# A change to a kernel

A Trainium2 kernel in Tile for eight cores. Each change is traced through the code before it is run; then its result is given, and at the end why.

## The reference

~~~python
import numpy as np
import jax
import jax.numpy as jnp
def _softmax(x, axis=-1):
    return jax.nn.softmax(x, axis=axis)
def _gelu(x):
    return jax.nn.gelu(x, approximate=True)
def _silu(x):
    return jax.nn.silu(x)
def _sigmoid(x):
    return jax.nn.sigmoid(x)
def _layernorm(x, axis=-1, eps=1e-05):
    m = jnp.mean(x, axis=axis, keepdims=True)
    v = jnp.var(x, axis=axis, keepdims=True)
    return (x - m) / jnp.sqrt(v + eps)
def _scatter_add(tgt, idx, src, axis=0):
    return tgt.at[idx].add(src)
def _segment_sum(src, seg, n):
    return jax.ops.segment_sum(src, seg, n)
kernel_name = 'mk_seq_postln_d1_jaxref_r8_bc5ac0'
def setup_float32(seed: int=0):
    np.random.seed(seed)
    _w = jnp.asarray
    def _L0_attn_setup():
        import jax, jax.numpy as jnp
        import numpy as np
        B, S, E, H = (2, 256, 512, 32)
        D = E // H
        ROPE_BASE = 10000.0
        MASK_VAL = -66504.0
        def _rope(x, cos, sin):
            x1, x2 = jnp.split(x, 2, axis=-1)
            return jnp.concatenate([x1 * cos - x2 * sin, x2 * cos + x1 * sin], axis=-1)
        key = jax.random.key(0)
        k1, k2, k3, k4, k5 = jax.random.split(key, 5)
        return {'hidden_states': jax.random.normal(k1, (B, S, E), dtype=jnp.float32), 'qkv_w': jax.random.normal(k2, (E, 3 * E), dtype=jnp.float32) * 0.02, 'qkv_b': jax.random.normal(k3, (3 * E,), dtype=jnp.float32) * 0.02, 'out_w': jax.random.normal(k4, (E, E), dtype=jnp.float32) * 0.02, 'out_b': jax.random.normal(k5, (E,), dtype=jnp.float32) * 0.02}
    _L0_attn_in = _L0_attn_setup()
    def _L0_ffn_setup():
        import jax, jax.numpy as jnp
        import numpy as np
        NUM_EXPERTS = 8
        RANK = 32
        ALPHA = 16.0
        TOP_K = 2
        TEMPERATURE = 1.0
        GAMMA = 0.5
        SOFT_TOPK_TEMP = 0.5
        N_GRAM = 2
        EPS = 1e-06
        key = jax.random.key(0)
        ks = jax.random.split(key, 6)
        d_in, d_out = (512, 512)
        Bsz, T = (4, 256)
        x = jax.random.normal(ks[0], (Bsz, T, d_in), dtype=jnp.float32)
        W = jax.random.normal(ks[1], (d_out, d_in), dtype=jnp.float32) / np.sqrt(d_in)
        b = jax.random.normal(ks[2], (d_out,), dtype=jnp.float32) * 0.01
        A = jax.random.normal(ks[3], (d_in, RANK), dtype=jnp.float32) / np.sqrt(d_in)
        Bmat = jax.random.normal(ks[4], (RANK, d_out), dtype=jnp.float32) * 0.01
        LiMEs = jax.random.normal(ks[5], (NUM_EXPERTS, RANK), dtype=jnp.float32) * 0.1
        return {'x': x, 'W': W, 'b': b, 'A': A, 'Bmat': Bmat, 'LiMEs': LiMEs}
    _L0_ffn_in = _L0_ffn_setup()
    _d = {'L0_attn_hidden_states': _L0_attn_in['hidden_states'], 'L0_attn_qkv_w': _L0_attn_in['qkv_w'], 'L0_attn_qkv_b': _L0_attn_in['qkv_b'], 'L0_attn_out_w': _L0_attn_in['out_w'], 'L0_attn_out_b': _L0_attn_in['out_b'], 'L0_ffn_W': _L0_ffn_in['W'], 'L0_ffn_b': _L0_ffn_in['b'], 'L0_ffn_A': _L0_ffn_in['A'], 'L0_ffn_Bmat': _L0_ffn_in['Bmat'], 'L0_ffn_LiMEs': _L0_ffn_in['LiMEs']}
    _x0 = _d['L0_attn_hidden_states']
    _d['L0_attn_hidden_states'] = jax.random.normal(jax.random.fold_in(jax.random.key(0), 1), (2, 1024, 512), dtype=_x0.dtype)
    del _x0
    return _d
def reference_float32(L0_attn_hidden_states, L0_attn_qkv_w, L0_attn_qkv_b, L0_attn_out_w, L0_attn_out_b, L0_ffn_W, L0_ffn_b, L0_ffn_A, L0_ffn_Bmat, L0_ffn_LiMEs):
    def _L0_attn_ref(hidden_states, qkv_w, qkv_b, out_w, out_b):
        import jax, jax.numpy as jnp
        import numpy as np
        B, S, E, H = (2, 256, 512, 32)
        D = E // H
        ROPE_BASE = 10000.0
        MASK_VAL = -66504.0
        def _rope(x, cos, sin):
            x1, x2 = jnp.split(x, 2, axis=-1)
            return jnp.concatenate([x1 * cos - x2 * sin, x2 * cos + x1 * sin], axis=-1)
        b, s, e = hidden_states.shape
        qkv = hidden_states @ qkv_w + qkv_b
        q, k, v = jnp.split(qkv, 3, axis=-1)
        q = q.reshape(b, s, H, D)
        k = k.reshape(b, s, H, D)
        v = v.reshape(b, s, H, D)
        half = D // 2
        inv_freq = 1.0 / ROPE_BASE ** (jnp.arange(0, half, dtype=jnp.float32) / half)
        ang = jnp.arange(s, dtype=jnp.float32)[:, None] * inv_freq[None, :]
        cos = jnp.cos(ang)[None, :, None, :]
        sin = jnp.sin(ang)[None, :, None, :]
        q = _rope(q, cos, sin)
        k = _rope(k, cos, sin)
        scale = 1.0 / jnp.sqrt(jnp.asarray(D, dtype=hidden_states.dtype))
        scores = jnp.einsum('bqhd,bkhd->bhqk', q, k) * scale
        causal = jnp.tril(jnp.ones((s, s), dtype=scores.dtype))
        scores = scores + (1.0 - causal) * MASK_VAL
        probs = jax.nn.softmax(scores, axis=-1)
        ctx = jnp.einsum('bhqk,bkhd->bqhd', probs, v).reshape(b, s, e)
        return ctx @ out_w + out_b
    def _L0_ffn_ref(x, W, b, A, Bmat, LiMEs):
        import jax, jax.numpy as jnp
        import numpy as np
        NUM_EXPERTS = 8
        RANK = 32
        ALPHA = 16.0
        TOP_K = 2
        TEMPERATURE = 1.0
        GAMMA = 0.5
        SOFT_TOPK_TEMP = 0.5
        N_GRAM = 2
        EPS = 1e-06
        Bsz, T, d_in = x.shape
        E = LiMEs.shape[0]
        scaling = ALPHA / RANK
        H = jnp.einsum('btd,od->bto', x, W) + b
        z = jnp.einsum('btd,dr->btr', x, A)
        anchors = jnp.arange(N_GRAM - 1, T, N_GRAM)
        H_slice = H[:, anchors, :E]
        delta_slice = jnp.einsum('bar,er->bae', z[:, anchors], LiMEs)
        H_scale = jnp.maximum(jnp.max(jnp.abs(H_slice)), EPS)
        d_scale = jnp.maximum(jnp.max(jnp.abs(delta_slice)), EPS)
        logits = ((1.0 - GAMMA) * (H_slice / H_scale) + GAMMA * (delta_slice / d_scale)) / TEMPERATURE
        probs = jax.nn.softmax(logits, axis=-1)
        topk_vals, _ = jax.lax.top_k(probs, TOP_K)
        thresh = topk_vals[..., -1:]
        mask = jax.nn.sigmoid((probs - thresh) / SOFT_TOPK_TEMP)
        weights = probs * mask
        weights = weights / (jnp.sum(weights, axis=-1, keepdims=True) + 1e-09)
        weights_full = jnp.repeat(weights, N_GRAM, axis=1)
        p_mix = jnp.einsum('bte,er->btr', weights_full, LiMEs)
        delta = jnp.einsum('btr,ro->bto', z * p_mix, Bmat) * scaling
        return H + delta
    x = L0_attn_hidden_states
    x = _layernorm(x + _L0_attn_ref(x, L0_attn_qkv_w, L0_attn_qkv_b, L0_attn_out_w, L0_attn_out_b), axis=-1)
    x = _layernorm(x + _L0_ffn_ref(x, L0_ffn_W, L0_ffn_b, L0_ffn_A, L0_ffn_Bmat, L0_ffn_LiMEs), axis=-1)
    return x
_drawn_inputs = setup_float32
def setup_float32(seed=0):
    import zlib
    import numpy as np
    out = dict(_drawn_inputs(seed))
    spreads = {}
    factors = {'L0_attn_qkv_w': 3.565,
     'L0_attn_qkv_b': 6.16,
     'L0_attn_out_w': 3.141,
     'L0_attn_out_b': 2.971,
     'L0_ffn_b': 8.0,
     'L0_ffn_A': 8.0,
     'L0_ffn_Bmat': 8.0,
     'L0_ffn_LiMEs': 8.0}
    for name, (base, spread) in spreads.items():
        noise = np.random.default_rng([zlib.crc32(name.encode()), seed]).standard_normal(out[name].shape)
        drawn = base * np.exp(spread * noise) if base else spread * noise
        out[name] = jnp.asarray(drawn.astype(out[name].dtype))
    for name, factor in factors.items():
        out[name] = (out[name] * factor).astype(out[name].dtype)
    return out
def setup_inputs():
    return {k: jnp.asarray(v).astype(jnp.bfloat16) for k, v in setup_float32(0).items()}
def reference(**inputs):
    out = reference_float32(**{k: v.astype(jnp.float32) for k, v in inputs.items()})
    return jax.tree.map(lambda v: v.astype(jnp.bfloat16), out)
~~~

## The kernel

This version passes the check below. Parts that the changes do not touch are left out, as marked.

~~~python
import numpy as np
import ml_dtypes
from concourse import mybir, bass
from concourse.libnrt import PhysicalAddress, logical_to_physical_core_id, get_dma_mask_from_physical
from concourse.bass import RemoteDMATransfer, Dst
AF = mybir.ActivationFunctionType
ALU = mybir.AluOpType
AX = mybir.AxisListType
ET = mybir.EngineType
BF = mybir.dt.bfloat16
# ... lines 11 to 17 stand in the diff
    return np.ascontiguousarray(a).astype(ml_dtypes.bfloat16)
def rope_tables():
    f = 1.0 / 10000.0 ** (np.arange(8, dtype=np.float32) / 8.0)
    ang = np.arange(S, dtype=np.float32)[None, :] * f[:, None]
    c, s = np.cos(ang), np.sin(ang)
    cos, sin = np.concatenate([c, c], axis=0), np.concatenate([-s, s], axis=0)
    return np.stack([np.tile(cos, (8, 1)), np.tile(sin, (8, 1))], axis=1)
def swap_matrix():
# ... lines 26 to 30 left out
def units_of(piece):
    us = []
    b = 4 * piece
    def unit(pair, segs):
        us.append([(slot, off, 2 * pair + slot, quad, kt, q0, n) for off, quad, kt, q0, n in segs for slot in (0, 1)])
    combos = [(0, 0), (1, 0), (0, 1), (1, 1)]
    if piece == 0:
        for segs in ([(0, 0, 0, 256), (256, 1, 128, 128)], [(0, 0, 256, 256), (256, 1, 256, 256)], [(0, 2, 256, 256), (256, 3, 384, 128)]):
            for pair, quad in combos:
                unit(pair, [(off, quad, kt, q0, n) for off, kt, q0, n in segs])
    else:
        for kt in range(b + 1):
            for pair, quad in combos:
                unit(pair, [(0, quad, kt, 0, 512)])
        for pair, quad in combos:
            unit(pair, [(0, quad, b + 1, 128, 384), (384, quad, b + 3, 384, 128)])
        for pair in (0, 1):
            unit(pair, [(0, 0, b + 2, 256, 256), (256, 1, b + 2, 256, 256)])
    return us
class Kernel:
    def __init__(self, tc, ins, outs):
        self.tc, self.nc, self.ins, self.outs = tc, tc.nc, ins, outs
    def run(self):
        tc, nc, ins = self.tc, self.nc, self.ins
        x = ins["L0_attn_hidden_states"]
        wqkv, bqkv = ins["L0_attn_qkv_w"], ins["L0_attn_qkv_b"]
# ... lines 57 to 59 left out
        V, G, P, T = nc.vector, nc.gpsimd, nc.scalar, nc.tensor
        with tc.sbuf_pool(name="const", bufs=1) as cp, \
                tc.sbuf_pool(name="work", bufs=2) as wp, \
                tc.psum_pool(name="ps_s", bufs=2) as ps_s, \
                tc.psum_pool(name="ps_acc", bufs=1) as ps_acc, \
                tc.psum_pool(name="ps_m", bufs=1) as ps_m:
            def sb(shape, dt, name):
                return cp.tile(shape, dt, name=name)
            flip = [0, True]
            def misc(dt=F32):
                flip[0] ^= 1
                tag = "yb" if flip[0] and flip[1] else "misc"
                return ps_m.tile([128, 512 if dt == F32 else 1024], dt, name=tag, tag=tag)
            ctxr = [sb([128, 4, 128], BF, f"ctxr{p}") for p in range(2)]
            mxr = sb([1, 8, 2], F32, "mxr")
            allout = sb([128, 8, 2, 512], BF, "allout")
            xt = [sb([128, 4, 512], BF, f"xt{h}") for h in range(2)]
            swap_d = nc.inline_tensor(np_bf16(swap_matrix()), name="swap_d")
            rope_d = nc.inline_tensor(np_bf16(rope_tables()), name="rope_d")
            qm_d = nc.inline_tensor(quad_masks(), name="qm_d")
            swap = sb([128, 128], BF, "swap")
            rope = [sb([128, 2, 512], BF, f"rope{h}") for h in range(2)]
            qm = sb([128, 2], F32, "qm")
# ... lines 83 to 95 stand in the diff
            nc.sync.dma_start(out=wq[:, :, 2, :], in_=wqkv[:, bass.ds(gs * 128 + 1024, 128)].rearrange("(c p) n -> p c n", p=128))
            nc.sync.dma_start(out=xt[1][:], in_=xrt[1])
            nc.sync.dma_start(out=rope[1][:], in_=rope_d[:, :, 512:1024])
            wo_s = sb([128, 4, 512], BF, "wo_s")
            nc.sync.dma_start(out=wo_s[:], in_=wo.rearrange("(c p) n -> p c n", p=128))
            w_s = sb([128, 4, 512], BF, "w_s")
            nc.sync.dma_start(out=w_s[:], in_=W.rearrange("(c p) n -> p c n", p=128))
            xres = sb([128, 2, 512], BF, "xres")
            for p in range(2):
                xp = x[0, bass.ds(gs * 128 + p * 512, 128), :].rearrange("(m two) e -> m two e", two=2)
                for two in range(2):
                    nc.sync.dma_start(out=xres[64 * two:64 * two + 64, p, :], in_=xp[:, two, :])
            a_s = sb([128, 4, R], BF, "a_s")
            nc.sync.dma_start(out=a_s[:], in_=A.rearrange("(c p) n -> p c n", p=128))
            bm_s = sb([R, 512], BF, "bm_s")
            nc.sync.dma_start(out=bm_s[:], in_=Bm[:, :])
            li_s = sb([NX, R], BF, "li_s")
            nc.sync.dma_start(out=li_s[:], in_=Li[:, :])
            rows = sb([1, 2, 512], BF, "rows")
            nc.sync.dma_start(out=rows[:, 0, :], in_=bo.rearrange("(o n) -> o n", o=1))
            nc.sync.dma_start(out=rows[:, 1, :], in_=bW.rearrange("(o n) -> o n", o=1))
            zeros = sb([128, 512], BF, "zeros")
            V.memset(zeros[:], 0.0)
            ident = sb([128, 128], BF, "ident")
            G.memset(ident[:], 1.0)
            G.affine_select(out=ident[:], in_=ident[:], pattern=[[1, 128]], compare_op=ALU.is_equal, fill=0.0, base=0, channel_multiplier=-1)
            ones = sb([1, 128], BF, "ones")
            V.memset(ones[:], 1.0)
            onesf = sb([1, 128], F32, "onesf")
            V.memset(onesf[:], 1.0)
            vq = sb([128, 8, 8, 17], BF, "vq")
            G.memset(vq[:], 1.0)
# ... lines 128 to 131 left out
            P.preload_act_table_set("natural_log_exp_and_others")
            wps = misc()
            for _ in range(8):
                T.matmul(wps[:], lhsT=zeros[:, 0:128], rhs=zeros[:], start=True, stop=True)
            bcol = sb([128, 2], F32, "bcol")
            bvb = sb([128, 128], F32, "bvb")
            def biases():
                ps = misc()
                for k in range(2):
                    T.matmul(ps[:, k:k + 1], lhsT=brow[:, k, :], rhs=ones[:, 0:1], start=True, stop=True)
                T.matmul(ps[:, 128:256], lhsT=ones[:], rhs=brow[:, 2, :], start=True, stop=True)
                V.tensor_copy(bcol[:], ps[:, 0:2])
                V.tensor_copy(bvb[:], ps[:, 128:256])
# ... lines 145 to 162 stand in the diff
                            P.activation(d["tb"][:, 0:n], d["ps"][:, 0:n], AF.Identity, bias=bcol[:, k:k + 1])
# ... lines 164 to 287 stand in the diff
            b16 = sb([128, 16], F32, "b16")
            identf = sb([128, 128], F32, "identf")
            def wcentre(o):
                st = wp.tile([128, 6], F32, name="bn", tag="bn")
                V.bn_stats(st[:], w_s[:, o, :])
                mv = wp.tile([128, 2], F32, name="mvw", tag="mvw")
                V.bn_aggr(mv[:], st[:])
                V.tensor_scalar(out=w_s[:, o, :], in0=w_s[:, o, :], scalar1=mv[:, 0:1], scalar2=None, op0=ALU.subtract)
            def wtrans(c):
                ps = misc(BF)
# ... lines 298 to 329 stand in the diff
            hd = sb([128, 16], F32, "hd")
            epsb = [sb([128, 1], F32, f"epsb{p}") for p in range(2)]
            banks = {}
            def ffn(p):
                d = {}
                def alloc():
                    if p == 0:
                        flip[1] = False
                        d["y"] = ps_m.tile([128, 512], F32, name="y0", tag="yb")[:]
                    else:
                        d["y"] = ps_s.tile([128, 2, 512], F32, name="st", tag="st")[:, 0, :]
                        t2 = ps_s.tile([128, 2, 512], F32, name="st", tag="st")
                        d["yT"], d["hz"] = t2[:, 0, :], t2[:, 1, :]
                    ybank[p] = d["y"]
                    T.matmul(d["y"], lhsT=ones[:], rhs=rows[:, 0, :], start=True, stop=False, skip_group_check=True)
                    if p == 1:
                        T.matmul(d["yT"], lhsT=zeros[:, 0:128], rhs=zeros[:], start=True, stop=False, skip_group_check=True)
                def resid():
                    T.matmul(d["y"], lhsT=ident[:], rhs=xres[:, p, :], start=False, stop=False, skip_group_check=True)
                    for c in range(4 * p):
                        T.matmul(d["yT"][:, c * 128:(c + 1) * 128], lhsT=rows[:, 0, c * 128:(c + 1) * 128], rhs=ones[:], start=False, stop=False, skip_group_check=True)
                        T.matmul(d["yT"][:, c * 128:(c + 1) * 128], lhsT=xres[:, p, c * 128:(c + 1) * 128], rhs=ident[:], start=False, stop=False, skip_group_check=True)
                def ymm(s):
                    T.matmul(d["y"], lhsT=ctxr[p][:, s, :], rhs=wo_s[:, s, :], start=False, stop=s == 3, skip_group_check=True)
                def stats():
                    st = wp.tile([128, 6], F32, name="bn", tag="bn")
                    V.bn_stats(st[:], d["y"])
                    d["mv"] = wp.tile([128, 2], F32, name="mva", tag="mva")
                    V.bn_aggr(d["mv"][:], st[:])
                    d["ve"] = wp.tile([128, 1], F32, name="ve", tag="ve")
                    V.tensor_scalar(out=d["ve"][:], in0=d["mv"][:, 1:2], scalar1=1e-5, scalar2=None, op0=ALU.add)
                    V.tensor_scalar(out=epsb[p][:], in0=d["ve"][:], scalar1=1e-5, scalar2=None, op0=ALU.mult)
                def yTmm(c):
                    for s in range(4):
                        T.matmul(d["yT"][:, c * 128:(c + 1) * 128], lhsT=wo_s[:, s, c * 128:(c + 1) * 128], rhs=ctxr[p][:, s, :], start=False, stop=s == 3, skip_group_check=True)
                def rstd():
                    d["rstd"] = sb([128, 1], F32, f"rstd{p}")
                    P.activation(d["rstd"][:], d["mv"][:, 1:2], AF.Ln, bias=eps[:])
                    P.activation(d["rstd"][:], d["rstd"][:], AF.Exp, scale=-0.5)
                def ybf():
                    d["yb"] = wp.tile([128, 512], BF, name="yb_", tag="yb_", bufs=1)
                    V.tensor_copy(d["yb"][:], d["y"])
                def ytr():
                    d["yT"] = misc(BF)
                    for c in range(4):
                        T.transpose(d["yT"][:, c * 128:(c + 1) * 128], d["yb"][:, c * 128:(c + 1) * 128], ident[:])
                    V.tensor_copy(yTs[p][:].rearrange("p c n -> p (c n)"), d["yT"][:, 0:512])
                def ycopy():
                    yv = yTs[p][:].rearrange("p c n -> p (c n)")
                    P.copy(yv[:, 0:256], d["yT"][:, 0:256])
                    V.tensor_copy(yv[:, 256:512], d["yT"][:, 256:512])
                def anchors():
                    if p == 0:
                        d["hz"] = misc()[:]
                    for c in range(4):
                        T.matmul(d["hz"][64 * p:64 * p + 64, 256:272], lhsT=yTs[p][:, c, 64:128], rhs=w16[:, c, :], start=c == 0, stop=c == 3)
                def heads():
# ... lines 387 to 389 left out
                        V.tensor_copy(rsa[:], d["rstd"][64:128, :])
# ... lines 391 to 393 left out
                def zmm():
# ... lines 395 to 397 left out
                def hmm(c):
                    T.matmul(d["y"], lhsT=yTs[p][:, c, :], rhs=WT[:, c, :], start=False, stop=False, skip_group_check=True)
                def bias():
# ... lines 401 to 406 left out
                def bias2():
# ... lines 408 to 417 left out
                ps = ps_m.tile([128, 512], F32, name="misc", tag="misc")
# ... lines 419 to 422 left out
            def routing():
                ps = ps_m.tile([128, 512], F32, name="misc", tag="misc")
# ... lines 425 to 439 left out
                V.reciprocal(rs[:], s2[:])
                dd = sb([128, 8], F32, "dd")
                V.tensor_scalar(out=dd[:], in0=e[:, 0:8], scalar1=e[:, 9:10], scalar2=rs[:], op0=ALU.subtract, op1=ALU.mult)
                P.activation(dd[:], dd[:], AF.Exp, scale=-4.0)
                V.tensor_scalar(out=dd[:], in0=dd[:], scalar1=1.0, scalar2=None, op0=ALU.add)
                V.reciprocal(dd[:], dd[:])
                wgt = sb([128, 8], F32, "wgt")
                sw = sb([128, 1], F32, "sw")
                V.scalar_tensor_tensor(out=wgt[:], in0=dd[:], scalar=1.0, in1=e[:, 0:8], op0=ALU.mult, op1=ALU.mult, accum_out=sw[:])
                V.scalar_tensor_tensor(out=sw[:], in0=s2[:], scalar=0.5e-9, in1=sw[:], op0=ALU.mult, op1=ALU.add)
                V.reciprocal(sw[:], sw[:])
                wb = sb([128, 8], BF, "wb")
                V.tensor_scalar(out=wb[:], in0=wgt[:], scalar1=sw[:], scalar2=None, op0=ALU.mult)
                ps = ps_m.tile([128, 1024], BF, name="misc", tag="misc")
                T.transpose(ps[0:8, 0:128], wb[:], ident[:])
                wT = sb([8, 128], BF, "wT")
                V.tensor_copy(wT[:], ps[0:8, 0:128])
                ps = ps_m.tile([128, 512], F32, name="misc", tag="misc")
                T.matmul(ps[0:R, 0:128], lhsT=li_s[:], rhs=wT[:], start=True, stop=True)
                zp = sb([R, 2, 2, 64], BF, "zp")
                for p in range(2):
                    V.tensor_tensor(out=zp[:, p], in0=ps[0:R, 64 * p:64 * p + 64].unsqueeze(1).to_broadcast([R, 2, 64]),
                                    in1=zT[:, 128 * p:128 * p + 128].rearrange("p (two m) -> p two m", two=2), op=ALU.mult)
                return zp
            def ln2(zp):
                mvs, rst = [], []
                for p in range(2):
                    T.matmul(ybank[p], lhsT=zp[:, p].rearrange("p two m -> p (two m)"), rhs=bm_s[:], start=False, stop=True, skip_group_check=True)
                for p in range(2):
                    y = ybank[p]
                    st = wp.tile([128, 6], F32, name="bn", tag="bn")
                    V.bn_stats(st[:], y)
                    mv = wp.tile([128, 2], F32, name="mvb", tag="mvb")
                    V.bn_aggr(mv[:], st[:])
                    r2 = sb([128, 1], F32, f"r2{p}")
                    P.activation(r2[:], mv[:, 1:2], AF.Ln, bias=epsb[p][:])
                    P.activation(r2[:], r2[:], AF.Exp, scale=-0.5)
                    mvs.append(mv)
                    rst.append(r2)
                for p in range(2):
                    nmr = sb([128, 1], F32, f"nmr{p}")
                    V.tensor_scalar(out=nmr[:], in0=mvs[p][:, 0:1], scalar1=rst[p][:], scalar2=-1.0, op0=ALU.mult, op1=ALU.mult)
                    P.activation(outt[:, p, 0:256], ybank[p][:, 0:256], AF.Identity, bias=nmr[:], scale=rst[p][:])
                    V.tensor_scalar(out=outt[:, p, 256:512], in0=ybank[p][:, 256:512], scalar1=rst[p][:], scalar2=nmr[:], op0=ALU.mult, op1=ALU.add)
            groups = [list(range(8))]
            with tc.collective(replica_groups=groups, shared_outs=[ctxr[0][:], ctxr[1][:], mxr[:], allout[:]], sems=5) as cc:
# ... lines 486 to 488 left out
                def exchange(p):
                    for arm in tc.SwitchCoreId([ET.Pool], n=128):
                        base, me = arm.logical - arm.logical % 8, arm.logical % 8
                        tr = []
                        for r in range(4):
                            ph = logical_to_physical_core_id(base + me // 4 * 4 + r, 0, trn_type="TRN2")
                            pa = PhysicalAddress.from_phys(ph)
                            m = get_dma_mask_from_physical(arm.pa.phys, ph) & (0x1111 << r)
                            assert bin(m).count("1") == 4
# ... lines 498 to 544 stand in the diff
                for s in range(4):
                    f1.ymm(s)
                for c in range(4):
                    f1.yTmm(c)
                f1.stats()
                f1.rstd()
                f1.ycopy()
                f1.anchors()
                f1.heads()
                local_max()
                cc.remote_dma_broadcast_einops(mxr[:], mx2[:], remote_sem=sm, repeat="R p f -> S p R f")
                f1.zmm()
                for c in range(4):
                    f1.hmm(c)
                f1.bias()
                f1.bias2()
                cc.wait_inc(sm, 16, acquire=[mxr[:]])
                ln2(routing())
                o = self.outs[0].rearrange("b (h r m two) e -> two m b r h e", h=2, r=4, two=2)
                for arm in tc.SwitchCoreId([ET.Pool, ET.SP, ET.Activation], n=128):
                    base, me = arm.logical - arm.logical % 8, arm.logical % 8
                    ph = logical_to_physical_core_id(base, 0, trn_type="TRN2")
# ... lines 567 to 572 left out
                    if me == 0:
                        for p in range(2):
                            cc.wait_inc(sg[p], 64, acquire=[allout[:, :, p, :]])
                            for k in range(4):
                                b, two = k // 2, k % 2
                                (nc.sync if k % 2 else nc.scalar).dma_start(out=o[two, :, b, :, p], in_=allout[64 * two:64 * two + 64, 4 * b:4 * b + 4, p, :])
# ... lines 579 to 581 left out
~~~

## The check

Each version is built for the chip and then run in the instruction-level simulator with its race detector on. The run must end, and the outputs must be finite and agree with the reference within bounds. A version can fail by a data race, a semaphore race, a deadlock, NaN or inf, wrong values, a read of memory that it has not written, or a refusal by the build. The simulator fills memory that was never written with NaN and refuses most reads of bytes that still belong to an earlier tile. Tile gives a tile its slot at its first write; tiles of one tag take their slots in the order in which the code first writes them, while other ready work may be reordered; a deadlock over slots is found when the kernel is built.

## Change 1, to the kernel above

~~~diff
--- before.py
+++ after.py
@@ -11,7 +11,6 @@
 F32 = mybir.dt.float32
 S, E, D = 1024, 512, 16
 R, NX = 32, 8
-LAG = 3
 def input_shard_spec():
     return {"L0_attn_hidden_states": ("core_a", None, None)}
 def np_bf16(a):
@@ -83,13 +82,13 @@
             wq = sb([128, 4, 3, 128], BF, "wq")
             brow = sb([1, 3, 128], BF, "brow")
             xrt = x[0].rearrange("(h t p) e -> h p t e", h=2, p=128)
-            nc.sync.dma_start(out=xt[0][:, 0:2], in_=xrt[0][:, 0:2])
+            for i in range(2):
+                nc.sync.dma_start(out=xt[0][:, 2 * i:2 * i + 2], in_=xrt[0][:, 2 * i:2 * i + 2])
             g = nc.scalar.partition_id() % 4
+            nc.scalar.dma_start(out=brow[:], in_=bqkv.rearrange("(o k n) -> o k n", o=1, k=3)[:, :, bass.ds(g * 128, 128)])
             for k in (1, 0):
                 nc.scalar.dma_start(out=wq[:, :, k, :], in_=wqkv[:, bass.ds(g * 128 + k * 512, 128)].rearrange("(c p) n -> p c n", p=128))
-            nc.scalar.dma_start(out=brow[:], in_=bqkv.rearrange("(o k n) -> o k n", o=1, k=3)[:, :, bass.ds(g * 128, 128)])
             nc.sync.dma_start(out=swap[:], in_=swap_d[:, :])
-            nc.sync.dma_start(out=xt[0][:, 2:4], in_=xrt[0][:, 2:4])
             nc.sync.dma_start(out=rope[0][:], in_=rope_d[:, :, 0:512])
             nc.sync.dma_start(out=qm[:], in_=qm_d[:, :])
             gs = nc.sync.partition_id() % 4
@@ -145,18 +144,26 @@
             xT = [sb([128, 4, 512], BF, f"xT{h}") for h in range(2)]
             QT = [sb([128, 512], BF, f"QT{h}") for h in range(2)]
             KQ = [[sb([128, 512], BF, f"KQ{q}{h}") for h in range(2)] for q in range(2)]
+            def xpose0():
+                ps = ps_s.tile([128, 2, 2, 4, 128], BF, name="st", tag="st")
+                for i in range(2):
+                    for t in range(2):
+                        for c in range(4):
+                            T.transpose(ps[:, i, t, c, :], xt[0][:, 2 * i + t, c * 128:(c + 1) * 128], ident[:])
+                    V.tensor_copy(xT[0][:, :, i * 256:(i + 1) * 256].rearrange("p c (t n) -> p t c n", t=2), ps[:, i])
             def xpose(h, t):
                 ps = misc(BF)
                 for c in range(4):
                     T.transpose(ps[:, c * 128:(c + 1) * 128], xt[h][:, t, c * 128:(c + 1) * 128], ident[:])
                 V.tensor_copy(xT[h][:, :, t * 128:(t + 1) * 128], ps[:, 0:512].rearrange("p (c n) -> p c n", c=4))
-            def proj(h, k, lo, n, act):
+            def proj(h, k, lo, n, ps, act):
                 d = {}
                 cs = slice(lo, lo + n)
-                def mm(c):
-                    if c == 0:
-                        d["ps"] = misc()
-                    T.matmul(d["ps"][:, 0:n], lhsT=wq[:, c, k, :], rhs=xT[h][:, c, cs], start=c == 0, stop=c == 3)
+                def mm(*chunks):
+                    if "ps" not in d:
+                        d["ps"] = ps()
+                    for c in chunks:
+                        T.matmul(d["ps"][:, 0:n], lhsT=wq[:, c, k, :], rhs=xT[h][:, c, cs], start=c == 0, stop=c == 3)
                     if c == 3:
                         d["tb"] = wp.tile([128, 512], BF, name="tb", tag="tb", bufs=3)
                         if act:
@@ -164,124 +171,89 @@
                         else:
                             V.tensor_scalar(out=d["tb"][:, 0:n], in0=d["ps"][:, 0:n], scalar1=bcol[:, k:k + 1], scalar2=None, op0=ALU.add)
                 def rot():
-                    ps = misc()
-                    T.matmul(ps[:, 0:n], lhsT=swap[:], rhs=d["tb"][:, 0:n], start=True, stop=True)
-                    tc_ = wp.tile([128, 512], BF, name="tc_", tag="tc_", bufs=3)
-                    V.tensor_tensor(out=tc_[:, 0:n], in0=d["tb"][:, 0:n], in1=rope[h][:, 0, cs], op=ALU.mult)
-                    ts = wp.tile([128, 512], BF, name="ts", tag="ts", bufs=3)
-                    V.tensor_tensor(out=ts[:, 0:n], in0=ps[:, 0:n], in1=rope[h][:, 1, cs], op=ALU.mult)
+                    d["sw"] = misc()
+                    T.matmul(d["sw"][:, 0:n], lhsT=swap[:], rhs=d["tb"][:, 0:n], start=True, stop=True)
+                    d["tc"] = wp.tile([128, 512], BF, name="tc_", tag="tc_", bufs=3)
+                    V.tensor_tensor(out=d["tc"][:, 0:n], in0=d["tb"][:, 0:n], in1=rope[h][:, 0, cs], op=ALU.mult)
+                def sin(q):
+                    d["ts", q] = ts = wp.tile([128, 512], BF, name="ts", tag="ts", bufs=4)
                     if k == 0:
-                        V.tensor_tensor(out=QT[h][:, cs], in0=tc_[:, 0:n], in1=ts[:, 0:n], op=ALU.add)
+                        V.tensor_tensor(out=ts[:, 0:n], in0=d["sw"][:, 0:n], in1=rope[h][:, 1, cs], op=ALU.mult)
                     else:
-                        V.tensor_tensor(out=tc_[:, 0:n], in0=tc_[:, 0:n], in1=ts[:, 0:n], op=ALU.add)
-                        for q in range(2):
-                            V.tensor_scalar(out=KQ[q][h][:, cs], in0=tc_[:, 0:n], scalar1=qm[:, q:q + 1], scalar2=None, op0=ALU.mult)
-                w = n / 512 * 0.26
-                return [(w, lambda c=c: mm(c)) for c in range(4)], (w, rot)
-            def vproj(h, t0, nt):
-                d = {}
-                def vt(t):
-                    if t == t0:
-                        d["ps"] = misc()
-                    ps = d["ps"]
+                        V.scalar_tensor_tensor(out=ts[:, 0:n], in0=d["sw"][:, 0:n], scalar=qm[:, q:q + 1], in1=rope[h][:, 1, cs], op0=ALU.mult, op1=ALU.mult)
+                def out(q):
+                    ts = d["ts", q]
+                    if k == 0:
+                        V.tensor_tensor(out=QT[h][:, cs], in0=d["tc"][:, 0:n], in1=ts[:, 0:n], op=ALU.add)
+                    else:
+                        V.scalar_tensor_tensor(out=KQ[q][h][:, cs], in0=d["tc"][:, 0:n], scalar=qm[:, q:q + 1], in1=ts[:, 0:n], op0=ALU.mult, op1=ALU.add)
+                return mm, rot, sin, out
+            def rope_pair(K, Q):
+                K[2](0)
+                Q[2](0)
+                K[3](0)
+                Q[3](0)
+                K[2](1)
+                K[3](1)
+            def vproj(h, t0):
+                ps = misc()
+                for t in (t0, t0 + 1):
                     for c in range(4):
-                        T.matmul(ps[:, t * 128:(t + 1) * 128], lhsT=xT[h][:, c, t * 128:(t + 1) * 128], rhs=wq[:, c, 2, :], start=c == 0, stop=c == 3)
-                    if t == t0 + nt - 1:
-                        V.tensor_tensor(out=vq[:, 4 * h + t0:4 * h + t0 + nt, :, 0:16], in0=ps[:, t0 * 128:(t + 1) * 128].rearrange("p (t n d) -> p t n d", t=nt, d=16),
-                                        in1=bvb[:].rearrange("p (n d) -> p n d", d=16).unsqueeze(1).to_broadcast([128, nt, 8, 16]), op=ALU.add)
-                return [(0.27, lambda t=t: vt(t)) for t in range(t0, t0 + nt)]
-            GAP = (None, None)
-            bg = []
-            credit = [0.0]
-            def add(*items, label=None):
-                for it in items:
-                    it = it if isinstance(it, list) else [it]
-                    bg.extend((c, f, None) for c, f in it)
-                if label:
-                    bg.append((0, lambda: None, label))
-            def drain(label):
-                while any(l == label for _, _, l in bg):
-                    c, f, l = bg.pop(0)
-                    if f:
-                        f()
-            def background(budget):
-                credit[0] = min(credit[0] + budget, 0.6)
-                n = 0
-                while bg:
-                    c, f, l = bg[0]
-                    if f is None:
-                        bg.pop(0)
-                        break
-                    if c > credit[0] + 0.1:
-                        break
-                    bg.pop(0)
-                    credit[0] -= c
-                    f()
-                    n += c > 0.1
-                return n
+                        T.matmul(ps[:, (t - t0) * 128:(t - t0 + 1) * 128], lhsT=xT[h][:, c, t * 128:(t + 1) * 128], rhs=wq[:, c, 2, :], start=c == 0, stop=c == 3)
+                V.tensor_tensor(out=vq[:, 4 * h + t0:4 * h + t0 + 2, :, 0:16], in0=ps[:, 0:256].rearrange("p (t n d) -> p t n d", t=2, d=16),
+                                in1=bvb[:].rearrange("p (n d) -> p n d", d=16).unsqueeze(1).to_broadcast([128, 2, 8, 16]), op=ALU.add)
             ctxs = [[sb([128, 2, 128], BF, f"ctxs{p}{i}") for i in range(2)] for p in range(2)]
             ctxT = [sb([128, 4, 2, 64], BF, f"ctxT{p}") for p in range(2)]
-            def attention(p, need, budget):
-                us = units_of(p)
-                acc = [ps_acc.tile([128, 2, 8, 17], F32, name=f"acc{i}") for i in range(2)]
-                last = {}
-                for u, segs in enumerate(us):
-                    for slot, off, j, quad, kt, q0, n in segs:
-                        for qi in range(q0 // 128, (q0 + n) // 128):
-                            last[qi // 2] = (u, slot, off, qi)
-                def scores(segs):
-                    st = ps_s.tile([128, 2, 512], F32, name="st", tag="st")
-                    for slot, off, j, quad, kt, q0, n in segs:
-                        T.matmul(st[:, slot, off:off + n], lhsT=KQ[quad][kt // 4][32 * j:32 * j + 32, (kt % 4) * 128:(kt % 4 + 1) * 128],
-                                 rhs=QT[p][32 * j:32 * j + 32, q0:q0 + n], start=True, stop=True)
-                    pt = wp.tile([128, 2, 512], BF, name="pt", tag="pt", bufs=8)
-                    w = segs[-1][1] + segs[-1][6]
-                    P.activation(pt[:, :, 0:w], st[:, :, 0:w], AF.Exp, scale=0.25)
-                    for slot, off, j, quad, kt, q0, n in segs:
-                        if slot == 0 and q0 == 128 * (kt - 4 * p):
-                            G.affine_select(out=pt[:, :, off:off + 128], in_=pt[:, :, off:off + 128], pattern=[[0, 2], [1, 128]],
-                                            compare_op=ALU.is_ge, fill=0.0, base=0, channel_multiplier=-1)
-                    return pt
-                def fill(i):
-                    T.matmul(acc[i][:].rearrange("p a b c -> p (a b c)"), lhsT=zeros[:, 0:128], rhs=zeros[:, 0:272], start=False, stop=False, skip_group_check=True)
-                def values(u, pt, busy=False):
-                    if u == 0:
-                        for i in range(2):
-                            T.matmul(acc[i][:].rearrange("p a b c -> p (a b c)"), lhsT=zeros[:, 0:128], rhs=zeros[:, 0:272], start=True, stop=False, skip_group_check=True)
-                    elif not busy:
-                        fill(1)
-                        if last[0][0] >= u:
-                            fill(0)
-                    for slot, off, j, quad, kt, q0, n in us[u]:
-                        for qi in range(q0 // 128, (q0 + n) // 128):
-                            o = off + qi * 128 - q0
-                            T.matmul(acc[qi // 2][:, qi % 2, 2 * j + quad, :], lhsT=pt[:, slot, o:o + 128], rhs=vq[:, kt, 2 * j + quad, :], start=False,
-                                     stop=last[qi // 2] == (u, slot, off, qi), skip_group_check=True)
+            units = [(p, segs) for p in range(2) for segs in units_of(p)]
+            last, first = {}, {}
+            for u, (p, segs) in enumerate(units):
+                first.setdefault(p, u)
+                for slot, off, j, quad, kt, q0, n in segs:
+                    for qi in range(q0 // 128, (q0 + n) // 128):
+                        last[p, qi // 2] = (u, slot, off + qi * 128 - q0)
+            accs = {}
+            def scores(u):
+                p, segs = units[u]
+                st = ps_s.tile([128, 2, 512], F32, name="st", tag="st")
+                for slot, off, j, quad, kt, q0, n in segs:
+                    T.matmul(st[:, slot, off:off + n], lhsT=KQ[quad][kt // 4][32 * j:32 * j + 32, (kt % 4) * 128:(kt % 4 + 1) * 128],
+                             rhs=QT[p][32 * j:32 * j + 32, q0:q0 + n], start=True, stop=True)
+                pt = wp.tile([128, 2, 512], BF, name="pt", tag="pt", bufs=9)
+                w = segs[-1][1] + segs[-1][6]
+                P.activation(pt[:, :, 0:w], st[:, :, 0:w], AF.Exp, scale=0.25)
+                for slot, off, j, quad, kt, q0, n in segs:
+                    if slot == 0 and q0 == 128 * (kt - 4 * p):
+                        G.affine_select(out=pt[:, :, off:off + 128], in_=pt[:, :, off:off + 128], pattern=[[0, 2], [1, 128]],
+                                        compare_op=ALU.is_ge, fill=0.0, base=0, channel_multiplier=-1)
+                return pt
+            def fill(p, i, start=False):
+                T.matmul(accs[p, i][:].rearrange("p a b c -> p (a b c)"), lhsT=zeros[:, 0:128], rhs=zeros[:, 0:272], start=start, stop=False, skip_group_check=True)
+            def values(u, pt):
+                p, segs = units[u]
+                if u == first[p]:
                     for i in range(2):
-                        if last[i][0] == u:
-                            finish_pair(i)
-                def finish_pair(i):
-                    rec = wp.tile([128, 2, 8], F32, name="rec", tag="rec")
-                    V.reciprocal(rec[:], acc[i][:, :, :, 16])
-                    for a in range(2):
-                        V.tensor_tensor(out=ctxs[p][i][:, a].rearrange("p (n d) -> p n d", d=16), in0=acc[i][:, a, :, 0:16],
-                                        in1=rec[:, a].unsqueeze(2).to_broadcast([128, 8, 16]), op=ALU.mult)
-                    ps = ps_acc.tile([128, 1024], BF, name=f"accT{i}", tag=f"acc{i}")
-                    for a in range(2):
-                        T.transpose(ps[:, a * 128:(a + 1) * 128], ctxs[p][i][:, a], ident[:])
-                    V.tensor_copy(ctxT[p][:, 2 * i:2 * i + 2], ps[:, 0:256].rearrange("p (a m two) -> p a two m", a=2, two=2))
-                pts = []
-                for u, segs in enumerate(us):
-                    if u in need:
-                        drain(need[u])
-                    pts.append(scores(segs))
-                    n = background(budget)
-                    if u >= LAG:
-                        if u - LAG == 0:
-                            drain(f"v{p}")
-                        values(u - LAG, pts[u - LAG], n > 0)
-                for u in range(len(us) - LAG, len(us)):
-                    values(u, pts[u])
+                        accs[p, i] = ps_acc.tile([128, 2, 8, 17], F32, name=f"acc{i}", tag=f"acc{i}")
+                        fill(p, i, True)
+                for slot, off, j, quad, kt, q0, n in segs:
+                    for qi in range(q0 // 128, (q0 + n) // 128):
+                        o = off + qi * 128 - q0
+                        T.matmul(accs[p, qi // 2][:, qi % 2, 2 * j + quad, :], lhsT=pt[:, slot, o:o + 128], rhs=vq[:, kt, 2 * j + quad, :], start=False,
+                                 stop=last[p, qi // 2] == (u, slot, o), skip_group_check=True)
+                for i in range(2):
+                    if last[p, i][0] == u:
+                        normalise(p, i)
+            def normalise(p, i):
+                acc = accs[p, i]
+                rec = wp.tile([128, 2, 8], F32, name="rec", tag="rec")
+                V.reciprocal(rec[:], acc[:, :, :, 16])
+                for a in range(2):
+                    V.tensor_tensor(out=ctxs[p][i][:, a].rearrange("p (n d) -> p n d", d=16), in0=acc[:, a, :, 0:16],
+                                    in1=rec[:, a].unsqueeze(2).to_broadcast([128, 8, 16]), op=ALU.mult)
+            def ctx_out(p, i):
+                ps = misc(BF)
+                for a in range(2):
+                    T.transpose(ps[:, a * 128:(a + 1) * 128], ctxs[p][i][:, a], ident[:])
+                V.tensor_copy(ctxT[p][:, 2 * i:2 * i + 2], ps[:, 0:256].rearrange("p (a m two) -> p a two m", a=2, two=2))
             WT = sb([128, 4, 512], BF, "WT")
             ac = sb([128, 4, R], BF, "ac")
             w16 = sb([128, 4, 16], BF, "w16")
@@ -298,32 +270,31 @@
                 for o in range(4):
                     T.transpose(ps[:, o * 128:(o + 1) * 128], w_s[:, o, c * 128:(c + 1) * 128], ident[:])
                 V.tensor_copy(WT[:, c, :], ps[:, 0:512])
-            def small_weights():
+            liT = sb([R, NX], BF, "liT")
+            aT = sb([R, 512], BF, "aT")
+            def small1():
                 V.tensor_scalar(out=bm_s[:], in0=bm_s[:], scalar1=0.5, scalar2=None, op0=ALU.mult)
                 V.tensor_copy(identf[:], ident[:])
                 ps = misc()
                 for c in range(4):
                     T.matmul(ps[:, 0:R], lhsT=inv[:], rhs=a_s[:, c, :], start=c == 0, stop=c == 3)
-                for c in range(4):
-                    V.tensor_tensor(out=ac[:, c, :], in0=a_s[:, c, :], in1=ps[:, 0:R], op=ALU.subtract)
+                V.tensor_tensor(out=ac[:], in0=a_s[:], in1=ps[:, 0:R].unsqueeze(1).to_broadcast([128, 4, R]), op=ALU.subtract)
+            def small2():
                 ps = misc(BF)
-                T.transpose(ps[0:R, 0:NX], li_s[:], ident[0:NX, 0:NX])
-                liT = sb([R, NX], BF, "liT")
-                V.tensor_copy(liT[:], ps[0:R, 0:NX])
-                aT = sb([R, 512], BF, "aT")
-                ps = misc(BF)
+                T.transpose(ps[0:R, 512:512 + NX], li_s[:], ident[0:NX, 0:NX])
                 for c in range(4):
                     T.transpose(ps[0:R, c * 128:(c + 1) * 128], ac[:, c, :], ident[:])
+                V.tensor_copy(liT[:], ps[0:R, 512:512 + NX])
                 V.tensor_copy(aT[:], ps[0:R, 0:512])
+            def small3():
                 ps = misc()
                 for c in range(4):
                     T.matmul(ps[:, c * 8:(c + 1) * 8], lhsT=aT[:, c * 128:(c + 1) * 128], rhs=liT[:], start=True, stop=True)
+                T.matmul(ps[:, 32:40], lhsT=ones[:], rhs=rows[:, 1, 0:8], start=True, stop=True)
                 V.tensor_copy(w16[:, :, 8:16], ps[:, 0:32].rearrange("p (c n) -> p c n", c=4))
                 V.tensor_copy(w16[:, :, 0:8], WT[:, :, 0:8])
-                ps = misc()
-                T.matmul(ps[:, 0:8], lhsT=ones[:], rhs=rows[:, 1, 0:8], start=True, stop=True)
                 V.memset(b16[:], 0.0)
-                V.tensor_copy(b16[:, 0:8], ps[:, 0:8])
+                V.tensor_copy(b16[:, 0:8], ps[:, 32:40])
             ybank = [None, None]
             yTs = [sb([128, 4, 128], BF, f"yTs{p}") for p in range(2)]
             zT = sb([R, 256], BF, "zT")
@@ -498,47 +469,57 @@
                             tr.append(RemoteDMATransfer(dma_engine_mask=m, src=ctxT[p][:, r].rearrange("p two m -> p (two m)"), dst=Dst(ctxr[p][:, me % 4, :], rid=pa.rid, pnc=pa.pnc, write_sem=sa[p].sem)))
                         cc.remote_dma_fused(tr)
                     cc.wait_inc(sa[p], 16, acquire=[ctxr[p][:]])
-                def emit(items):
-                    for c, f in items:
-                        f()
-                xpose(0, 0)
-                xpose(0, 1)
+                def acc_bank(i):
+                    return lambda: ps_acc.tile([128, 512], F32, name=f"pj{i}", tag=f"acc{i}")
+                K0, Q0 = (proj(0, k, 0, 256, acc_bank(1 - k), True) for k in (1, 0))
+                K1, Q1 = (proj(0, k, 256, 256, acc_bank(1 - k), True) for k in (1, 0))
+                K2, Q2 = (proj(1, k, 0, 512, misc, False) for k in (1, 0))
+                xpose0()
                 biases()
-                ks, kr = proj(0, 1, 0, 256, True)
-                qs, qr = proj(0, 0, 0, 256, True)
-                emit(ks)
-                emit(qs)
-                emit([kr, qr])
-                ks, kr = proj(0, 1, 256, 256, True)
-                qs, qr = proj(0, 0, 256, 256, True)
-                add((0.27, lambda: xpose(0, 2)), (0.27, lambda: xpose(0, 3)), ks, qs, kr, qr, label="c1")
-                add(vproj(0, 0, 4), label="v0")
-                for t in range(4):
-                    add((0.27, lambda t=t: xpose(1, t)))
-                ks, kr = proj(1, 1, 0, 512, False)
-                qs, qr = proj(1, 0, 0, 512, False)
-                vs = vproj(1, 0, 4)
-                add(qs, ks[0], GAP, qr, label="h1")
-                attention(0, {4: "c1"}, 0.35)
-                drain("h1")
-                add(label="v1")
-                add((0, lambda: exchange(0)))
-                add(ks[1:], GAP, GAP, kr, vs, label="k1")
-                for o in range(4):
-                    add((0.01, lambda o=o: wcentre(o)))
-                for c in range(4):
-                    add((0.27, lambda c=c: wtrans(c)))
-                add((0.5, small_weights))
+                K0[0](0, 1, 2, 3)
+                Q0[0](0, 1, 2, 3)
+                K0[1]()
+                Q0[1]()
+                rope_pair(K0, Q0)
+                K1[0](0, 1, 2, 3)
+                Q1[0](0, 1, 2, 3)
                 f0, f1 = ffn(0), ffn(1)
-                add((0.3, f0.alloc), (0.3, f0.resid))
-                for s in range(4):
-                    add((0.26, lambda s=s: f0.ymm(s)))
-                add((0, f0.stats), (0, f0.ybf), GAP, GAP, (0, f0.rstd), (0.27, f0.ytr), GAP, GAP, (0.2, f0.anchors), (0.27, f0.zmm), GAP, (0, f0.heads))
-                for c in range(4):
-                    add((0.26, lambda c=c: f0.hmm(c)))
-                add((0.1, f0.bias), GAP, (0.26, f0.bias2), label="f0")
-                attention(1, {16: "k1"}, 0.35)
-                drain("f0")
+                bg = {
+                    0: [K1[1], Q1[1], lambda: rope_pair(K1, Q1)],
+                    1: [lambda: vproj(0, 0)], 2: [lambda: vproj(0, 2)],
+                    3: [lambda: xpose(1, 0)], 4: [lambda: xpose(1, 1)], 5: [lambda: xpose(1, 2)], 6: [lambda: xpose(1, 3)],
+                    7: [lambda: Q2[0](0, 1), lambda: ctx_out(0, 0)], 8: [lambda: Q2[0](2, 3)],
+                    9: [lambda: K2[0](0, 1), Q2[1], lambda: Q2[2](0), lambda: Q2[3](0)], 10: [lambda: K2[0](2, 3)],
+                    12: [K2[1], lambda: K2[2](0), lambda: K2[3](0), lambda: K2[2](1), lambda: K2[3](1)],
+                    13: [lambda: vproj(1, 0)], 14: [lambda: vproj(1, 2)],
+                    16: [lambda: ctx_out(0, 1), lambda: exchange(0)],
+                    17: [lambda: wcentre(0)], 18: [lambda: wcentre(1), small1], 19: [lambda: wcentre(2), small2], 20: [lambda: wcentre(3)],
+                    21: [lambda: wtrans(0)], 22: [lambda: wtrans(1)], 23: [lambda: wtrans(2)], 24: [lambda: wtrans(3)], 25: [small3],
+                    26: [f0.alloc, f0.resid, lambda: f0.ymm(0)], 27: [lambda: f0.ymm(1), lambda: f0.ymm(2)], 28: [lambda: f0.ymm(3), f0.stats, f0.ybf],
+                    30: [f0.rstd, f0.ytr], 32: [f0.anchors, f0.zmm, f0.heads], 33: [lambda: f0.hmm(0), lambda: f0.hmm(1), f0.bias], 34: [lambda: f0.hmm(2), lambda: f0.hmm(3), f0.bias2],
+                }
+                pts = []
+                done = 0
+                for u in range(len(units)):
+                    pts.append(scores(u))
+                    for fn in bg.get(u, ()):
+                        fn()
+                    lag = 3 if u < first[1] else max(2, 5 - max(0, u - 30) // 2)
+                    if u not in bg and u > 6:
+                        p = units[done][0]
+                        if (p, 1) in accs:
+                            fill(p, 1)
+                    while done <= u - lag:
+                        values(done, pts[done])
+                        done += 1
+                while done < len(units):
+                    values(done, pts[done])
+                    if done == last[1, 0][0] + 1 or done == len(units) - 1:
+                        if done == len(units) - 1:
+                            ctx_out(1, 1)
+                        else:
+                            ctx_out(1, 0)
+                    done += 1
                 exchange(1)
                 f1.alloc()
                 f1.resid()
~~~

### Trace

1. The diff in order.
 - `LAG` is removed; no other printed line of the new code uses it.
 - DMA loads: `xt[0]` is loaded in two halves in a loop on sync, and `brow` moves ahead of `wq` on scalar. Same buffers and bytes.
 - `xpose0` is added: one `st` tile in `ps_s`, then a copy to `xT[0]`.
 - `proj` takes a PSUM allocator, and its rotation splits into `rot`, `sin(q)` and `out(q)`; it touches tags `tc_` (3) and `ts` (now 4), `KQ` and `QT`.
 - `rope_pair` is new, and `vproj` now covers two t-tiles.
 - The credit scheduler and `attention` are replaced by global `units`, `scores`, `values`, `normalise` and `ctx_out`; tags `acc0`, `acc1`, `pt` (9 bufs), `misc` and `yb`.
 - `small_weights` becomes `small1`, `small2` and `small3`.
 - The main schedule becomes a table `bg` keyed by unit, with a loop over units and a variable lag.

2. DMA loads. For i = 0, 1 the slices are 0:2 and 2:4, so all four t-tiles of `xt[0]` are written before `xpose0` reads `xt[0][:, 2 * i + t, ...]`. `brow` has the same slice as before and is read in `biases`. Closed.

3. `xpose0` shape. `[128, 2, 2, 4, 128]` bf16 is 4096 bytes per partition, two banks, equal to an `st` tile `[128, 2, 512]` fp32. Each i fills 2·4·128·2 = 2048 bytes, one bank. The copy views both sides as p, t, c, n. PSUM tally: `st` 2×2 banks, `acc0`/`acc1` 2, `misc`/`yb` 2, so 8 in all. It fits.

4. Do the projection banks collide with accumulators? K (k=1) uses `acc_bank(0)` and Q uses `acc_bank(1)`. K0 and Q0 are drained by `P.activation` into `tb`; K1 and Q1 take the same tags next. `accs[0, i]` takes them at values(0), which runs at u=3, after K1 and Q1 have been evacuated in program order. Closed.

5. `misc` alternation, two one-buffer tags. At u=0, K1[1] and Q1[1] each hold a `sw` tile, one per tag, and `rope_pair` reads both before any further `misc()`. At 7, Q2 takes tag A and `ctx_out` takes B; at 8, Q2 finishes A. At 9, K2 takes A, `Q2[1]` takes B and B is read at once; K2 finishes at 10. At 12, `K2[1]` takes the next tag, A, which is already free since K2 finished at 10. No crossing of slots appears.

6. The new vector forms: `scalar_tensor_tensor` with `in0=d["sw"]` in PSUM and `in1=rope` in SBUF has one PSUM tensor input, which respects the PSUM limit that the Trainium skill's "PSUM — Partial Sum Buffer" page sets for VectorE. (tc·qm) + (sw·qm·sin) equals qm·(tc + sw·sin), so the algebra holds. `small1` likewise has one PSUM input, broadcast over four. `small3` writes disjoint columns with single-shot matmuls, so bit clearing costs no partial sum.

7. Units. `units_of(0)` has 3 seg groups times 4 combos, so units 0 to 11. `units_of(1)` has 5·4 + 4 + 2 = 26, so units 12 to 37. Hence `first[1]` = 12. For piece 0, group 0 touches qi 0 and 1, and groups 1 and 2 touch qi 2 and 3. So `last[0, 0]` is at unit 3 and `last[0, 1]` is at unit 11. For piece 1, the (b+1) group ends at 12+23 = 35 and touches qi 1; the final two units touch qi 2 and 3. So `last[1, 0]` is unit 35 and `last[1, 1]` is unit 37.

8. Who writes `ctxs[p][i]`? Only `normalise(p, i)`, called in `values(u)` at `if last[p, i][0] == u:`. Its reader is `ctx_out(p, i)`, through `T.transpose(..., ctxs[p][i][:, a], ident[:])`. The question is whether each `ctx_out` comes after its `normalise` in the code.

9. Loop order per trip is `pts.append(scores(u))`, then `for fn in bg.get(u, ()): fn()`, then `while done <= u - lag: values(...)`. First trips: lag 3, so values(0) is at u=3, and values(3) is at u=6. `ctx_out(0, 0)` is in `bg[7]`, after normalise(0, 0) at u=6. Closed for that one.

10. Middle trips. At u=11 the lag is 3, so values(8) runs and `done` becomes 9. At u=12 the condition `u < first[1]` fails, and the lag is `max(2, 5 - max(0, u - 30) // 2)` = 5. At u=12 the limit is 7, at u=13 it is 8: nothing runs. u=14 gives values(9), u=15 gives values(10), u=16 gives values(11).

11. `bg[16]` is `[lambda: ctx_out(0, 1), lambda: exchange(0)]`, and it runs before the while loop of u=16. At that moment `done` is 11 and values(11) has not been emitted, so normalise(0, 1) has not been emitted either. `ctx_out(0, 1)` therefore transposes `ctxs[0][1]` before the code has any write to it.

12. Could another line write it? `ctxs` is created by `sb` in a one-buffer pool, with no memset in the printed code, and `normalise` is its only writer. Could Tile move the write earlier? Tile derives order from traced accesses, so the later write of `ctxs[0][1]` is a write after the read and is held behind the transposes. The read finds an unwritten tile on every schedule. No schedule rescues it.

13. What follows: the transposes read bytes never written by this tile, `ctxT[0][:, 2:4]` takes that content, and `exchange(0)` ships it. If the read itself were let through, NaN would appear later in the outputs; the read comes first.

14. Remaining places. At u=37 the lag is 2, so `done` becomes 36. The tail runs values(36), then `done == last[1, 0][0] + 1` = 36 gives `ctx_out(1, 0)`, after values(35). Then values(37) and `ctx_out(1, 1)`. Both are in order. `pt` with 9 slots against a lag of at most 5 is wide enough. The keep-alive `fill(p, 1)` at u=15 sees done=10, with `accs[0, 1]` still open, and adds zeros. `vproj(1, 0)` and `vproj(1, 2)` at 13 and 14 precede the kt ≥ 4 values. `KQ[.][1]` is written at 12, before scores of kt=4 at unit 28. `QT[1]` is written at 9, before unit 12.

15. Weighing: one fault, certain and independent of timing. The lag jumps from 3 to 5 at unit 12, so unit 11's values land at u=16 behind the background entry that consumes them. The forecast is a read of never-written memory in `ctx_out(0, 1)`; NaN in the output is the second possibility, if such a read is only seen by its effect.

Verdict before the run: it reads memory that it has not written, or goes out of bounds (chance of passing: 4 in 100).

### Result

The version produced NaN or inf.

~~~text
concourse.bass_interp.WorkerFailure: Worker process crashed during simulation: 1 (exit code 1), 2 (exit code 1), 3 (exit code 1), 4 (exit code 1), 5 (exit code 1), 6 (exit code 1), 7 (exit code 1), 8 (exit code 1)
Worker 1 raised bass_rust.NonfiniteError: misc_610 has 32768 nan elements, 100%
(The other workers' errors are in this exception's `raised`, and on stderr.)
~~~

## Trying a fix

Step 11 found this fault: `ctx_out(0, 1)` in `bg[16]` precedes `values(11)`. The message's 32768 NaN elements, 100%, equal the 128 x 256 that its `V.tensor_copy` reads; `misc_610` fits its `misc(BF)` tile. It must follow that trip's values, so entry 17 suits it.

~~~diff
--- before.py
+++ after.py
@@ -493,6 +493,6 @@
                     12: [K2[1], lambda: K2[2](0), lambda: K2[3](0), lambda: K2[2](1), lambda: K2[3](1)],
                     13: [lambda: vproj(1, 0)], 14: [lambda: vproj(1, 2)],
-                    16: [lambda: ctx_out(0, 1), lambda: exchange(0)],
-                    17: [lambda: wcentre(0)], 18: [lambda: wcentre(1), small1], 19: [lambda: wcentre(2), small2], 20: [lambda: wcentre(3)],
+                    17: [lambda: ctx_out(0, 1), lambda: exchange(0), lambda: wcentre(0)],
+                    18: [lambda: wcentre(1), small1], 19: [lambda: wcentre(2), small2], 20: [lambda: wcentre(3)],
                     21: [lambda: wtrans(0)], 22: [lambda: wtrans(1)], 23: [lambda: wtrans(2)], 24: [lambda: wtrans(3)], 25: [small3],
                     26: [f0.alloc, f0.resid, lambda: f0.ymm(0)], 27: [lambda: f0.ymm(1), lambda: f0.ymm(2)], 28: [lambda: f0.ymm(3), f0.stats, f0.ybf],
~~~

`values(11)` ends trip 16, so `normalise(0, 1)` now precedes both calls of trip 17, and the `misc` order is unchanged. Trip 16 gains `fill(0, 1)`, which adds zeros to a still open accumulator. `exchange(0)` stays ahead of `f0.ymm` at 26. The remaining risk is a fault that the NaN hid, likely around `f0.bias`, whose left-out body now runs before `hmm(2)`. Chance of passing: 85 in 100.

The patched version passed the check.

The pass confirms that writer-before-reader order cures the fault; the patched version was not run on a chip. It adds no wait beyond the missing order, but `ctx_out(0, 1)` and `exchange(0)` are issued after `scores(17)`, one trip closer to `f0.ymm` at 26. The remark on `f0.bias` guessed at left-out lines; no fault showed there.

## Why change 1 failed

Rule, from the code: a tile's reader must follow its writer in traced order. Tile orders accesses as they are traced, so it cannot supply a write that the code emits later. Before the change `finish_pair` protected these lines: it wrote `ctxs[p][i]` and transposed it in one call. The change split it into `normalise` and `ctx_out`, for piece 0 joined only by the lag and the table.

On a chip the result would be wrong too (not run): `ctx_out(0, 1)` is called once, so `exchange(0)` would ship whatever `ctxs[0][1]` held, and the later normalised values would never reach `ctxT[0][:, 2:4]`.

The trace in hindsight. The trace had the cause right, but not the form of the report. Steps 10 and 11 decided it, and the recount agrees with them.

Step 13's "the read comes first" is false as to the report: the run let the read pass and named NaN in `misc_610`. Its "NaN would appear later in the outputs" is false as to the report too: the run stopped at this intermediate tile, before any output was checked. Step 15 ranked "a read of never-written memory" first and NaN second; the run gave NaN.

Step 12 rested on printed lines alone for the missing memset; an all-NaN tile fits that no left-out line wrote `ctxs[0][1]`. The other recounted unit numbers (3, 11, 35, 37) hold. The patched version passed, so no second fault showed.

To carry over. When a software pipeline's lag changes partway through a loop with a fixed table of background steps, recount at the switch which trip emits each producer, and check that it comes before the table entry that reads its tile.
